# A change to a kernel

A Trainium2 kernel in Tile. Each change is traced through the code before it is run; then its result is given, and at the end why.

## The inputs

From the reference program:

~~~python
kernel_name = 'mk_xattn_ffn_d2_seqx_r8_87b434'
~~~

The reference program's inputs, by name, type and shape:

~~~text
x: float32 [32, 64, 512]
ctx_4096: float32 [32, 64, 512]
L0_xattn_Wq: float32 [512, 4096]
L0_xattn_bq: float32 [4096]
L0_xattn_Wkv: float32 [512, 2048]
L0_xattn_bkv: float32 [2048]
L0_xattn_Wo: float32 [4096, 512]
L0_xattn_bo: float32 [512]
L0_ffn_gate_w: float32 [512, 8]
L0_ffn_up_w: float32 [512, 1024]
L0_ffn_down_w: float32 [1024, 512]
L0_ffn_fc1_w: float32 [512, 256]
L0_ffn_fc2_w: float32 [256, 512]
L0_ffn_expert_w: float32 [256, 256]
L0_ffn_ln_gamma: float32 [512]
L0_ffn_ln_beta: float32 [512]
L1_xattn_wq: float32 [512, 512]
L1_xattn_wk: float32 [128, 512]
L1_xattn_wv: float32 [128, 512]
L1_xattn_wo: float32 [512, 512]
L1_xattn_ln_w: float32 [512]
L1_ffn_W_gate: float32 [512, 8]
L1_ffn_b_gate: float32 [8]
L1_ffn_W_e: float32 [8, 512, 512]
L1_ffn_b_e: float32 [8, 512]
~~~

## The kernel

This version passes the check below. Parts that the changes do not touch are left out, as marked.

~~~python
import math
from contextlib import ExitStack
import concourse.bass as bass
import concourse.tile as tile
from concourse import mybir
from concourse.masks import make_identity
from concourse._compat import with_exitstack
F32 = mybir.dt.float32
I32 = mybir.dt.int32
AF = mybir.ActivationFunctionType
ALU = mybir.AluOpType
AX = mybir.AxisListType
PSUM = bass.MemoryType.PSUM
P = 128
T = 2048
HID = 512
KT = HID // P
CH = 512
NC = T // CH
TT = CH // P
NG = 8
NE = 8
EPS = 1e-5
@with_exitstack
def layers(ctx: ExitStack, tc: tile.TileContext, a: dict, out: bass.AP):
    nc = tc.nc
    nc.scalar.preload_act_table_set("natural_log_exp_and_others")
    const = ctx.enter_context(tc.tile_pool(name="const", bufs=1))
    xpool = ctx.enter_context(tc.tile_pool(name="xres", bufs=1))
    work = ctx.enter_context(tc.tile_pool(name="work", bufs=2))
    small = ctx.enter_context(tc.tile_pool(name="small", bufs=4))
    banks = ExitStack()
    pools = {"psum": banks.enter_context(tc.tile_pool(name="psum", bufs=2, space=PSUM))}
    dram = ctx.enter_context(tc.tile_pool(name="dram", bufs=1, space=bass.MemoryType.DRAM))
    arena = xpool.tile([P, NE, KT, HID], F32, tag="arena", name="arena")
    cells = arena.rearrange("p e k n -> p (e k n)")
    def quarters(at, n):
        return cells[:, at : at + n * 512].rearrange("p (i k n) -> p i k n", k=2, n=256)
    rows_q = [quarters(0, 7), quarters(3584, 7)]
    ctx_q = [
        cells[:, at : at + KT * CH].rearrange("p (k n) -> p k n", k=KT) for at in (7168, 9216)
    ]
    wq_sums, wo_sums, o_sums = (quarters(at, 3) for at in (11264, 12800, 14336))
    up_sums = [quarters(at, 3) for at in (7168, 8704)]
    down_sums = [quarters(at, 3) for at in (0, 1536)]
    row_sums, hid_sums = quarters(3072, 4), [quarters(at, 3) for at in (11264, 12800)]
    gamma, beta = cells[:, 10240:10752], cells[:, 10752:11264]
    ctxT = [
        cells[:, at : at + KT * CH].rearrange("p (k n) -> p k n", k=KT)
        for at in (14336, 5120, 7168, 11264)
    ]
    mix_slots = [cells[:, 10240 + 512 * i : 10752 + 512 * i] for i in range(4)]
    route_rows, route_T = arena[:, 7], arena[:, 6]
    def t8(name):
        return work.tile([P, 4, 512], F32, tag="t8", name=name, bufs=4)
    def t4(name):
        return work.tile([P, 2, 512], F32, tag="t4", name=name, bufs=3)
    def t2(name):
        return work.tile([P, 512], F32, tag="t2", name=name, bufs=7)
    def ps_mm(name):
        return pools["psum"].tile(
            [P, 512], F32, tag="mm", name=name, bufs=pools.get("mm", 4)
        )
    def ps_sc(name):
        return pools["psum"].tile([P, 512], F32, tag="sc", name=name, bufs=2)
    def ps_sc2(name):
        return pools["psum"].tile([P, 2, 512], F32, tag="sc2", name=name, bufs=2)
    def ps_tr(name):
        return pools["psum"].tile([P, 512], F32, tag="tr", name=name, bufs=2)
    def accumulate(ps, pairs):
        for i, (lhsT, rhs) in enumerate(pairs):
            nc.tensor.matmul(ps, lhsT, rhs, start=(i == 0), stop=(i == len(pairs) - 1))
    def pin(ins):
        return tc.keep_in_program_order(ins)
    def accumulate_next(ps, pairs):
        for i, (lhsT, rhs) in enumerate(pairs):
            pin(
                nc.tensor.matmul(ps, lhsT, rhs, start=(i == 0), stop=(i == len(pairs) - 1))
            )
    weights = xpool.tile([P, 2, 5120], F32, tag="weights", name="weights")
    def rows(ap):
        return ap.rearrange("(k p) n -> p k n", p=P)
    def part(w, at, k, n):
        return w[:, at : at + k * n].rearrange("p (k n) -> p k n", k=k)
    def load_attn0(g, slot):
        w = weights[:, slot]
        wq, wk = part(w, 0, KT, 512), part(w, 2048, KT, P)
        wv, wo = part(w, 2560, KT, P), part(w, 3072, 4, HID)
        nc.sync.dma_start(wk, rows(a["Wkv"][:, g * P : (g + 1) * P]))
        nc.sync.dma_start(wq, rows(a["Wq"][:, g * 512 : (g + 1) * 512]))
        nc.sync.dma_start(wv, rows(a["Wkv"][:, (NG + g) * P : (NG + g + 1) * P]))
        nc.sync.dma_start(wo, rows(a["Wo"][g * 512 : (g + 1) * 512, :]))
        return wq, wk, wv, wo
    def load_up():
        w = weights[:, 0]
        up, latent = part(w, 0, KT, 1024), part(w, 4096, KT, 256)
        nc.sync.dma_start(up, rows(a["up_w"]))
        return up, latent
# ... lines 99 to 118 left out
    def load_down():
        w = weights[:, 1]
        down, fc2 = part(w, 0, 8, HID), part(w, 4096, 2, HID)
        nc.sync.dma_start(down, rows(a["down_w"]))
        nc.sync.dma_start(fc2, rows(a["fc2_w"]))
        return down, fc2
    def load_attn1():
        w = weights.rearrange("p i n -> p (i n)")
        kT = [w[:, i : i + CH] for i in (0, 512, 1024, 5632)]
        vb = [part(w, i, 8, P) for i in (1536, 2560, 3584, 4608)]
        wq, wo = part(w, 6144, KT, HID), part(w, 8192, 4, HID)
        wkv = t4("w_kv")
        wk, wv = (wkv[:, i, :].rearrange("p (k n) -> p k n", k=KT) for i in range(2))
        nc.sync.dma_start(wk, rows(a["wk1"]))
        nc.sync.dma_start(wv, rows(a["wv1"]))
        nc.sync.dma_start(wq, rows(a["wq1"]))
        nc.sync.dma_start(wo, rows(a["wo1"]))
        return wq, wk, wv, wo, kT, vb
    def load_experts(es):
        for e in es:
            nc.sync.dma_start(arena[:, e], rows(a["W_e"][e]))
    X = xpool.tile([P, NC * TT, HID], F32, tag="x", name="x")
    xs = [X[:, i, :] for i in range(NC * TT)]
    def load_ctx(c, dst):
        nc.sync.dma_start(dst, rows(a["ctxT"][:, c * CH : (c + 1) * CH]))
# ... lines 144 to 150 left out
    def constant(name, shape, src):
        t = const.tile(shape, F32, tag=name, name=name)
        nc.gpsimd.dma_start(t, src)
        return t
    def gate_columns(name, src):
        t = const.tile([P, KT, 32], F32, tag=name, name=name)
        nc.gpsimd.memset(t, 0.0)
        nc.gpsimd.dma_start(t[:, :, 0:NE], rows(src))
        return t
    ident = const.tile([P, P], F32, tag="ident", name="ident")
# ... lines 161 to 168 left out
    head_mask = const.tile([P, NG], F32, tag="head_mask", name="head_mask")
# ... lines 170 to 172 left out
        base=0, pattern=[[-16, NG]], channel_multiplier=1,
# ... lines 174 to 176 left out
        base=15, pattern=[[16, NG]], channel_multiplier=-1,
    )
    odd_mask = const.tile([P, 2], F32, tag="odd_mask", name="odd_mask")
# ... lines 180 to 182 left out
    pair_mask = const.tile([P, 32], F32, tag="pair_mask", name="pair_mask")
# ... lines 184 to 186 left out
    earlier = const.tile([P, NE, NE], F32, tag="earlier", name="earlier")
# ... lines 188 to 190 left out
        base=0, pattern=[[1, NE], [-1, NE]], channel_multiplier=0,
    )
    before = const.tile([P, P], F32, tag="before", name="before")
    nc.gpsimd.memset(before, 1.0)
    nc.gpsimd.affine_select(
        out=before, in_=before, compare_op=ALU.is_gt, fill=0.0,
        base=0, pattern=[[1, P]], channel_multiplier=-1,
    )
    ones = const.tile([P, P], F32, tag="ones", name="ones")
    nc.gpsimd.memset(ones, 1.0)
    steps = const.tile([P, 64], F32, tag="steps", name="steps")
    nc.gpsimd.iota(
        steps, pattern=[[1, 64]], base=0, channel_multiplier=0,
        allow_small_or_imprecise_dtypes=True,
    )
    GROUPS = [range(0, NC - 1), range(NC - 1, NC)]
    CAP = [len(cs) * CH for cs in GROUPS]
    NB = [2 * cap // P + NE - 1 for cap in CAP]
    xg = [dram.tile([NE * cap, HID], F32, name=f"xg{i}") for i, cap in enumerate(CAP)]
    yg = [dram.tile([nb * P, HID], F32, name=f"yg{i}") for i, nb in enumerate(NB)]
    start_row = const.tile([P, 2, NE], F32, tag="start_row", name="start_row")
    for i, cap in enumerate(CAP):
        nc.gpsimd.iota(
            start_row[:, i, :], pattern=[[cap, NE]], base=0, channel_multiplier=0,
            allow_small_or_imprecise_dtypes=True,
        )
    zero = const.tile([P, P], F32, tag="zero", name="zero")
    nc.gpsimd.memset(zero, 0.0)
    clearings = ([], [])
    waits = mybir.DependencyInfo(mybir.DependencyClass.Sync, mybir.DependencyReason.DATA)
    def clear_lists(e):
        for i, cap in enumerate(CAP):
            ins = nc.sync.dma_start(
                xg[i][e * cap : (e + 1) * cap, :].rearrange("(p m) (k n) -> p (m k) n", p=P, n=P),
                zero[:, None, :].broadcast_to([P, cap // P * KT, P]),
            )
            clearings[i].append(ins.ins)
    def gate_parts(gate, features, ps, name):
        for k in range(KT):
            rhs = features(k)
            rows32 = ps[32 * k : 32 * k + 32, :]
            if len(rhs.shape) == 3:
                rows32 = rows32.rearrange("p (i n) -> p i n", i=rhs.shape[1])
            pin(
                nc.tensor.matmul(
                    rows32, gate[:, k, :], rhs, start=True, stop=True, tile_position=(0, 32 * k)
                )
            )
        parts = t2(f"gp_{name}")
        nc.scalar.copy(parts, ps)
        return parts
    def gate_sums(parts, ps, name):
        for t in range(TT):
            s = slice(t * P, (t + 1) * P)
            pin(nc.tensor.transpose(ps[:, s], parts[:, s], ident))
        logits = small.tile([P, TT, NE], F32, tag="lg", name=f"lgs_{name}")
        pin(
            nc.vector.tensor_reduce(
                logits, ps.rearrange("p (t k e) -> p t e k", t=TT, k=KT)[:, :, 0:NE, :],
                AX.X, ALU.add,
            )
        )
        return logits
    def inv_sqrt(v, name):
        y = small.tile(v.shape, F32, tag="rsqrt", name=f"rs_{name}")
# ... lines 256 to 258 left out
        half = small.tile(v.shape, F32, tag="half", name=f"hf_{name}")
        nc.vector.tensor_scalar(half, v, -0.5, None, ALU.mult)
        u = small.tile(v.shape, F32, tag="newton", name=f"nw_{name}")
        for _ in range(3):
# ... lines 263 to 266 left out
    def row_stats(tiles, name, rms=False):
        mv = small.tile([P, len(tiles), 2], F32, tag="mv", name=f"mv_{name}")
        for t, x in enumerate(tiles):
            st = small.tile([P, 6], F32, tag="bnst", name=f"st_{name}_{t}")
            nc.vector.bn_stats(st, x)
            nc.vector.bn_aggr(mv[:, t, :], st)
        v = small.tile([P, len(tiles)], F32, tag="var", name=f"v_{name}")
        if rms:
            nc.vector.tensor_scalar(
                v, mv[:, :, 1], 1.0 + EPS, EPS * EPS, ALU.mult, ALU.add
            )
        else:
            nc.vector.tensor_scalar(v, mv[:, :, 1], EPS, None, ALU.add)
        return mv, inv_sqrt(v, name)
    def softmax(dst, ps, scale, name):
        d3 = dst.rearrange("p (g m) -> p g m", g=8)
        p3 = ps.rearrange("p (g m) -> p g m", g=8)
        mx = small.tile([P, 8], F32, tag="mx", name=f"mx_{name}")
        nc.vector.tensor_reduce(mx, p3, AX.X, ALU.max)
        nc.vector.tensor_tensor(d3, p3, mx[:, :, None].broadcast_to([P, 8, 64]), ALU.subtract)
        nc.scalar.activation(dst, dst, AF.Exp, scale=scale)
        sm = small.tile([P, 8], F32, tag="sm", name=f"sm_{name}")
        nc.vector.tensor_reduce(sm, d3, AX.X, ALU.add)
        rs = small.tile([P, 8], F32, tag="rs", name=f"rs_{name}")
        nc.vector.reciprocal(rs, sm)
        nc.vector.tensor_tensor(d3, d3, rs[:, :, None].broadcast_to([P, 8, 64]), ALU.mult)
    def chunk_stats(c, name, rms=False):
        return row_stats(xs[c * TT : (c + 1) * TT], name, rms)
    def q_heads(qT, h):
        v = qT.rearrange("p a (b n) -> p (a b) n", n=P)
        return v[:, (h // 2) * 8 : (h // 2) * 8 + 8, (h % 2) * 64 : (h % 2) * 64 + 64]
    def q_pair(qT, p, b):
        return qT.rearrange("p a (b n) -> p (a b) n", n=P)[:, p * 8 + b, :]
    def add_to_x(i, ps):
        nc.vector.tensor_tensor(xs[i], ps, xs[i], ALU.add)
    def left_sums(engine, a11, a12, a21, a22, sums):
        s1, s2, s4 = (sums[:, i] for i in range(3))
        engine.tensor_tensor(s1, a21, a22, ALU.add)
        engine.tensor_tensor(s2, s1, a11, ALU.subtract)
        engine.tensor_tensor(a21, a11, a21, ALU.subtract)
        engine.tensor_tensor(s4, a12, s2, ALU.subtract)
        return {"11": a11, "12": a12, "22": a22, "1": s1, "2": s2, "3": a21, "4": s4}
    def right_sums(engine, b11, b12, b21, b22, sums, t3=None):
        t1, t2, t4 = (sums[:, i] for i in range(3))
        t3 = b12 if t3 is None else t3
        engine.tensor_tensor(t1, b12, b11, ALU.subtract)
        engine.tensor_tensor(t2, b22, t1, ALU.subtract)
        engine.tensor_tensor(t3, b22, b12, ALU.subtract)
        engine.tensor_tensor(t4, b21, t2, ALU.subtract)
        return {"11": b11, "21": b21, "22": b22, "1": t1, "2": t2, "3": t3, "4": t4}
    def quarter(ps, pairs, first=True):
        ps = ps.rearrange("p (m n) -> p m n", m=2)
        for m in range(2):
# ... lines 320 to 329 left out
    def w_quarters(w):
        return [w[:, 2 * i : 2 * i + 2, j * 256 : (j + 1) * 256] for i in range(2) for j in range(2)]
# ... lines 332 to 353 left out
    def attn0_keys(g, c, w):
        n = f"a{g}_{c}"
        pk = ps_mm(f"pk_{n}")
        ct = ctx_q[c % 2]
        accumulate_next(pk, [(w[1][:, k, :], ct[:, k, :]) for k in range(KT)])
        kT = t2(f"kT_{n}")
        nc.scalar.activation(kT, pk, AF.Identity, bias=bkv[:, g : g + 1])
        return kT
    def attn0_values(g, c, w):
        n = f"a{g}_{c}"
        pv = ps_mm(f"pv_{n}")
        ct = ctx_q[c % 2]
        for t in range(TT):
            s = slice(t * P, (t + 1) * P)
            accumulate_next(pv[:, s], [(ct[:, k, s], w[2][:, k, :]) for k in range(KT)])
        v = t2(f"v_{n}")
        nc.vector.tensor_copy(v, pv)
        return v
# ... lines 372 to 377 left out
        def with_bias(ps, heads, name):
            u = t2(f"{name}_{n}")
            for m in range(2):
                nc.scalar.activation(
                    u[:, m * 256 : (m + 1) * 256], ps[:, m * 256 : (m + 1) * 256], AF.Identity,
                    bias=bq[:, 4 * g + 2 * heads + m : 4 * g + 2 * heads + m + 1],
                )
            return u
        def close(heads, half, ps, u):
            nc.vector.tensor_tensor(
                q5[:, heads, :, 4 * half : 4 * half + 4, :],
                ps.rearrange("p (m b q) -> p m b q", m=2, q=64),
                u.rearrange("p (m b q) -> p m b q", m=2, q=64),
                ALU.add,
            )
# ... lines 393 to 417 left out
    def attn0_scores(g, c, kT, qT):
        n = f"a{g}_{c}"
        at = t4(f"at_{n}")
        for p in range(2):
            sc = ps_sc(f"sc_{n}_{p}")
            for b in range(8):
                s = slice(b * 64, (b + 1) * 64)
                accumulate_next(sc[:, s], [(q_pair(qT, p, b), kT[:, s])])
            softmax(at[:, p, :], sc, 1.0 / math.sqrt(128), f"{n}_{p}")
        return at
    def attn0_turn(g, c, at):
        n = f"o{g}_{c}"
        atT = work.tile([P, TT, 2, P], F32, tag="t4", name=f"atT_{n}", bufs=3)
        for p in range(2):
            pt = ps_mm(f"pt_{n}_{p}").rearrange("p (t n) -> p t n", t=TT)
            for t in range(TT):
                pin(
                    nc.tensor.transpose(pt[:, t, :], at[:, p, t * P : (t + 1) * P], ident)
                )
            nc.scalar.copy(atT[:, :, p, :], pt)
        return atT
# ... lines 439 to 459 left out
        def add(tokens, half, ps):
            i = c * TT + 2 * tokens
            dst = X[:, i : i + 2, half * 256 : (half + 1) * 256]
            nc.vector.tensor_tensor(dst, ps.rearrange("p (m n) -> p m n", m=2), dst, ALU.add)
# ... lines 464 to 489 left out
    def open_visit(v):
        w = w_next
        k11, k12, k21, k22 = w_quarters(w[0])
        visits[v] = {"w": w, "q": left_sums(nc.gpsimd, k11, k21, k12, k22, wq_sums)}
# ... lines 494 to 499 left out
    for i in range(len(order) + 1):
# ... lines 501 to 513 left out
        for _ in range(3):
            next(q, None)
        for _ in range(2):
# ... lines 517 to 524 left out
        for _ in range(3):
# ... lines 526 to 528 left out
        if i % 2 == 0:
            if i > 0:
                visit["o"] = right_sums(nc.gpsimd, *w_quarters(visit["w"][3]), wo_sums)
            if i // 2 + 1 < len(visits):
                w_next = load_attn0(order[i + 2][1], (i // 2 + 1) % 2)
        else:
            if i // 2 + 1 < len(visits):
                open_visit(i // 2 + 1)
            else:
                nc.sync.dma_start(gamma, a["gamma"].broadcast_to([P, HID]))
                nc.sync.dma_start(beta, a["beta"].broadcast_to([P, HID]))
                up, latent = load_up()
                ups = []
                for j in range(2):
                    k11, k12, k21, k22 = w_quarters(up[:, :, j * 512 : (j + 1) * 512])
                    ups.append(left_sums(nc.gpsimd, k11, k21, k12, k22, up_sums[j]))
            if i % 4 == 1:
                clear_lists(i // 4)
        if i + 1 < len(order):
            cn, gn = order[i + 1]
            if cn not in rights:
                rights[cn] = attn0_in(cn)
            w = visits[(i + 1) // 2]["w"]
            kT, v = attn0_keys(gn, cn, w), attn0_values(gn, cn, w)
            if gn == NG - 1 and cn + 2 < NC:
                load_ctx(cn + 2, ctx_q[cn % 2])
    down, fc2 = load_down()
# ... lines 556 to 588 left out
    def ffn_route(c, parts):
        n = f"f{c}"
        logits = gate_sums(parts, ps_sc(f"lg_{n}"), n)
        top = small.tile([P, TT, NE], F32, tag="top", name=f"top_{n}")
        for t in range(TT):
            nc.vector.max(top[:, t, :], logits[:, t, :])
        rw = small.tile([P, TT], F32, tag="rw", name=f"rw_{n}")
        nc.vector.tensor_tensor(rw, top[:, :, 0], top[:, :, 1], ALU.add)
        return rw
# ... lines 598 to 610 left out
    def ffn_up(c, right):
        hs = [t8(f"hs_f{c}_{j}").rearrange("p i (k n) -> p i k n", k=2) for j in range(2)]
        def half(j):
            n, left = f"f{c}_{j}", ups[j]
            def keep(ps, name):
                u = t2(f"{name}_{n}")
                nc.scalar.copy(u, ps)
                return u
            def close(block, ps, u):
                h = hs[j][:, block].rearrange("p k n -> p (k n)")
                nc.vector.tensor_tensor(h, ps, u, ALU.add)
                nc.scalar.activation(h, h, AF.Relu)
                nc.gpsimd.tensor_tensor(h, h, h, ALU.mult)
# ... lines 624 to 649 left out
        for _ in range(7):
# ... lines 651 to 663 left out
        def both(left, right):
            return [(lefts[j][left], downs[j][right]) for j in range(2)]
        def add(tokens, half, ps):
            dst = s8[:, 2 * tokens : 2 * tokens + 2, half * 256 : (half + 1) * 256]
            nc.vector.tensor_tensor(dst, ps.rearrange("p (m n) -> p m n", m=2), dst, ALU.add)
# ... lines 669 to 715 left out
    pools["psum"] = banks.enter_context(tc.tile_pool(name="psum1", bufs=2, space=PSUM))
    pools["mm"] = 2
    key_slots = bo
    def attn1_keys(c):
        n = f"k{c}"
        pk = ps_mm(f"pk_{n}")
        accumulate_next(pk, [(wk1[:, k, :], ctxT[c][:, k, :]) for k in range(KT)])
        nc.scalar.copy(kT1[c], pk)
        pv = ps_mm(f"pv_{n}")
        for t in range(TT):
            s = slice(t * P, (t + 1) * P)
            accumulate_next(pv[:, s], [(ctxT[c][:, k, s], wv1[:, k, :]) for k in range(KT)])
        v, swapped = t2(f"v_{n}"), t2(f"vs_{n}")
        nc.scalar.copy(v, pv)
        nc.sync.dma_start(swapped[0:64, :], v[64:128, :])
        nc.sync.dma_start(swapped[64:128, :], v[0:64, :])
        return v, swapped
    def attn1_blocks(c, v, swapped):
        for r in range(2):
            half = slice(64 * r, 64 * r + 64)
            for i in range(2):
# ... lines 737 to 744 left out
                )
    def norm_row(c, t, stats, h, i=None):
        mv, rstd = stats
        i = t if i is None else i
        pin(
            nc.vector.tensor_scalar(
                h, xs[c * TT + t], mv[:, i, 0:1], rstd[:, i : i + 1], ALU.subtract, ALU.mult
            )
        )
    def turn_row(t, h, res, name):
        pt = ps_tr(f"pt_{name}_{t}").rearrange("p (k n) -> p k n", k=KT)
        for k in range(KT):
            pin(
                nc.tensor.transpose(pt[:, k, :], h[:, k * P : (k + 1) * P], ident)
            )
        nc.scalar.copy(res[:, :, t * P : (t + 1) * P], pt)
    def attn1_mask(c, b):
        i = (c * 8 + b) % 4
        kb = key_slots[:, i * P : (i + 1) * P]
        pin(
            nc.gpsimd.tensor_tensor(
                kb.rearrange("p (r m) -> p r m", r=2),
                kT1[c][:, None, b * 64 : (b + 1) * 64].broadcast_to([P, 2, 64]),
                odd_mask[:, :, None].broadcast_to([P, 2, 64]),
                ALU.mult,
            )
        )
        return kb
    def attn1_scores(c, b, qT, kb):
        n = f"b{c}_{b}"
        at = t4(f"at_{n}").rearrange("p u (i n) -> p (u i) n", i=2)
# ... lines 776 to 782 left out
        for u in range(2):
            s4 = sc[u][:, :, 0:256].rearrange("p i (g m) -> p i g m", m=64)
            a4 = at[:, 2 * u : 2 * u + 2, :].rearrange("p i (g m) -> p i g m", m=64)
            mx = small.tile([P, 2, 4], F32, tag="mx", name=f"mx_{n}_{u}")
# ... lines 787 to 807 left out
    def attn1_mix(c, b, atT, oT):
# ... lines 809 to 828 left out
        pin(
            nc.gpsimd.tensor_tensor(
                oT[:, :, (b % 2) * 64 : (b % 2) * 64 + 64],
                z.rearrange("p (j q) -> p j q", j=4), t.rearrange("p (j q) -> p j q", j=4),
                ALU.mult,
            )
        )
    def attn1_out(k, oT, halves):
        for i in halves:
            pp = ps_mm(f"pp_{k}_{i}")[:, 0:256]
            ss = slice(256 * i, 256 * i + 256)
            accumulate_next(pp, [(oT[:, j, :], wo1[:, j, ss]) for j in range(4)])
            x = xs[k][:, ss]
            nc.vector.tensor_tensor(x, pp, x, ALU.add)
    def attn1_queries(c, rT, qT, j, halves):
        for i in halves:
            pq = ps_mm(f"pq_b{c}_{j}_{i}")[:, 0:256]
            ss = slice(256 * i, 256 * i + 256)
            accumulate_next(
                pq, [(wq1[:, k, j * P : (j + 1) * P], rT[:, k, ss]) for k in range(KT)]
            )
            nc.scalar.copy(
                q_heads(qT, j)[:, 4 * i : 4 * i + 4], pq.rearrange("p (b q) -> p b q", q=64)
            )
    counts, slots = {}, {}
    def route_parts(c, fT):
        n = f"e{c}"
        return gate_parts(gate1, lambda k: fT[:, k, :], ps_tr(f"gp_{n}"), n)
    def route_keep(c, parts):
        n = f"e{c}"
        logits = gate_sums(parts, ps_tr(f"lg_{n}"), n)
        pin(
            nc.vector.tensor_tensor(
                logits, logits, b_gate[:, None, :].broadcast_to([P, TT, NE]), ALU.add
            )
        )
        rank = small.tile([P, TT, NE], F32, tag="rank", name=f"rank_{n}", bufs=2)
        shape = [P, TT, NE, NE]
        other = logits[:, :, None, :].broadcast_to(shape)
        own = logits[:, :, :, None].broadcast_to(shape)
        tmp = t2(f"cmp_{n}").rearrange("p (i t e f) -> p i t e f", i=2, t=TT, e=NE)
# ... lines 870 to 879 left out
        keep = small.tile([P, TT, NE], F32, tag="keep", name=f"keep_{n}")
        pin(nc.vector.tensor_scalar(keep, rank, 1.5, None, ALU.is_lt))
        return keep
    def route_places(c, keep):
# ... lines 884 to 889 left out
        tot = small.tile([P, 2, TT, NE], F32, tag="tot", name=f"tot_{n}", bufs=2)
        pin(nc.vector.tensor_copy(tot, cnt[:, 0:64].rearrange("p (i t e) -> p i t e", i=2, t=TT)))
        run = small.tile([P, TT + 1, NE], F32, tag="run", name=f"run_{n}", bufs=2)
        if i in counts:
            pin(nc.vector.tensor_copy(run[:, 0, :], counts[i]))
        else:
            pin(nc.vector.memset(run[:, 0, :], 0.0))
        for t in range(TT):
            pin(nc.vector.tensor_tensor(run[:, t + 1, :], run[:, t, :], tot[:, 1, t, :], ALU.add))
        counts[i] = run[:, TT, :]
        pos = small.tile([P, TT, NE], F32, tag="pos", name=f"pos_{n}")
        pin(nc.vector.tensor_tensor(pos, tot[:, 0], run[:, 0:TT, :], ALU.add))
        slots[c] = (pos, keep)
        return chosen(pos, keep, start_row[:, i, :], n)
    scatters = ([], [])
    def route_row(c, h, at, t, r):
        i = 0 if c in GROUPS[0] else 1
        ins = pin(
            nc.gpsimd.indirect_dma_start(
                out=xg[i],
                out_offset=bass.IndirectOffsetOnAxis(ap=at[:, r, t : t + 1], axis=0),
                in_=h[:, t, :],
                in_offset=None,
            )
        )
        for other in scatters[i]:
            tc.declare_no_dep(ins.ins, other, reason="rows of a list are distinct")
        for clearing in clearings[i]:
            tc.add_manual_dep(ins.ins, clearing.name, waits, reason="cleared before")
        scatters[i].append(ins.ins)
    def chosen(pos, keep, offset, name):
        q = small.tile([P, TT, NE], F32, tag="q", name=f"q_{name}", bufs=2)
        pin(nc.vector.tensor_tensor(q, pos, offset[:, None, :].broadcast_to([P, TT, NE]), ALU.add))
        pin(nc.vector.tensor_tensor(q, q, keep, ALU.mult))
        two = small.tile([P, 2, TT], F32, tag="two", name=f"two_{name}", bufs=2)
        pin(nc.vector.tensor_reduce(two[:, 1, :], q, AX.X, ALU.max))
        pin(nc.vector.tensor_reduce(two[:, 0, :], q, AX.X, ALU.add))
        pin(nc.vector.tensor_tensor(two[:, 0, :], two[:, 0, :], two[:, 1, :], ALU.subtract))
        at = small.tile([P, 2, TT], I32, tag=f"at_{name}", name=f"at_{name}", bufs=1)
        pin(nc.vector.tensor_copy(at, two))
        return at
    def close_lists(i):
        n = f"l{i}"
        top = CAP[i] // P
        lst = small.tile([P, 3, NE], F32, tag="lst", name=f"lst_{n}", bufs=2)
        cmp = small.tile([P, NE, 12], F32, tag="cmp", name=f"cmp_{n}", bufs=1)
        pin(nc.vector.tensor_scalar(lst[:, 2, :], counts[i], 1.0 / P, None, ALU.mult))
        pin(
            nc.vector.tensor_tensor(
                cmp[:, :, 0:top],
                lst[:, 2, :, None].broadcast_to([P, NE, top]),
                steps[:, None, 0:top].broadcast_to([P, NE, top]),
                ALU.is_gt,
            )
        )
        pin(nc.vector.tensor_reduce(lst[:, 0, :], cmp[:, :, 0:top], AX.X, ALU.add))
        pin(
            nc.vector.tensor_tensor(
                cmp[:, :, 0:NE], lst[:, 0, None, :].broadcast_to([P, NE, NE]), earlier, ALU.mult
            )
        )
        pin(nc.vector.tensor_reduce(lst[:, 1, :], cmp[:, :, 0:NE], AX.X, ALU.add))
        pin(nc.vector.tensor_tensor(lst[:, 2, :], lst[:, 0, :], lst[:, 1, :], ALU.add))
        nb = NB[i]
        own = small.tile([1, 32, NE], F32, tag="own", name=f"own_{n}", bufs=1)[:, 0:nb, :]
        blk = small.tile([1, 4, 32], F32, tag="blk", name=f"blk_{n}", bufs=1)[:, :, 0:nb]
        pin(
            nc.vector.tensor_tensor(
                own,
                lst[0:1, 2, None, :].broadcast_to([1, nb, NE]),
                steps[0:1, 0:nb, None].broadcast_to([1, nb, NE]),
                ALU.is_le,
            )
        )
        pin(nc.vector.tensor_reduce(blk[:, 0, :], own, AX.X, ALU.add))
        pin(nc.vector.tensor_scalar(blk[:, 0, :], blk[:, 0, :], float(NE - 1), None, ALU.min))
        pin(
            nc.vector.tensor_tensor(
                own, own, lst[0:1, 0, None, :].broadcast_to([1, nb, NE]), ALU.mult
            )
        )
        pin(nc.vector.tensor_reduce(blk[:, 1, :], own, AX.X, ALU.add))
        pin(nc.vector.tensor_tensor(blk[:, 1, :], steps[0:1, 0:nb], blk[:, 1, :], ALU.subtract))
        pin(
            nc.vector.tensor_scalar(
                blk[:, 1, :], blk[:, 1, :], float(top - 1), float(P), ALU.min, ALU.mult
            )
        )
        pin(nc.vector.tensor_scalar(blk[:, 2, :], blk[:, 0, :], float(CAP[i]), None, ALU.mult))
        pin(nc.vector.tensor_tensor(blk[:, 1, :], blk[:, 1, :], blk[:, 2, :], ALU.add))
        bi = small.tile([1, 2, 32], I32, tag="bi", name=f"bi_{n}", bufs=2)[:, :, 0:nb]
        pin(nc.vector.tensor_copy(bi, blk[:, 0:2, :]))
        return bi, lst
    def token_rows(i, lst):
        n = f"l{i}"
        off = small.tile([P, NE], F32, tag="off", name=f"off_{n}", bufs=1)
        pin(nc.vector.tensor_scalar(off, lst[:, 1, :], float(P), None, ALU.mult))
        return [chosen(*slots[c], off, f"{n}_{c}") for c in GROUPS[i]]
    def load_rows(i, j0, bi):
        xr = t8(f"xr_{i}_{j0}")
        for j in range(j0, min(j0 + 4, NB[i])):
            v = nc.values_load(
                bi[0:1, 1, j : j + 1], engines=[mybir.EngineType.SP],
                min_val=0, max_val=NE * CAP[i] - P,
                skip_runtime_bounds_check_because="an expert's list and a block within it",
            )
            load = nc.sync.dma_start(xr[:, j - j0, :], xg[i][bass.ds(v, P), :])
            for ins in scatters[i]:
                tc.add_manual_dep(load.ins, ins.name, waits, reason="all rows are written")
        return xr
    def block_turn(i, j, xr):
        pt = ps_tr(f"px_{i}_{j}").rearrange("p (k n) -> p k n", k=KT)
        for k in range(KT):
            pin(
                nc.tensor.transpose(pt[:, k, :], xr[:, j % 4, k * P : (k + 1) * P], ident)
            )
        xT = t2(f"xT_{i}_{j}").rearrange("p (k n) -> p k n", k=KT)
        nc.scalar.copy(xT, pt)
        return xT
    def block_expert(i, j, xT, bi):
        n = f"{i}_{j}"
        v = [
            nc.values_load(
                bi[0:1, 0, j : j + 1], engines=[e], min_val=0, max_val=NE - 1,
                skip_runtime_bounds_check_because="a count of lists, cut at NE - 1",
            )
            for e in (mybir.EngineType.PE, mybir.EngineType.DVE)
        ]
        py = ps_mm(f"py_{n}")
        flat = arena.rearrange("p e k n -> p (e k) n")
        accumulate_next(
            py, [(xT[:, k, :], flat[:, bass.ds(v[0] * KT + k, 1), :]) for k in range(KT)]
        )
        y = t2(f"y_{n}")
        pin(nc.vector.tensor_tensor(y, py, be1[:, bass.ds(v[1], 1), :], ALU.add))
        nc.scalar.activation(y, y, AF.Relu, scale=0.5)
        nc.scalar.dma_start(yg[i][j * P : (j + 1) * P, :], y)
    def gather(i, u, t, at, ys):
        for r in range(2):
            nc.gpsimd.indirect_dma_start(
                out=ys[:, r, :],
                out_offset=None,
                in_=yg[i],
                in_offset=bass.IndirectOffsetOnAxis(ap=at[u][:, r, t : t + 1], axis=0),
            )
    def combine(c, t, ys):
        x = xs[c * TT + t]
        pin(nc.vector.tensor_tensor(ys[:, 0, :], ys[:, 0, :], ys[:, 1, :], ALU.add))
        pin(nc.vector.tensor_tensor(x, x, ys[:, 0, :], ALU.add))
        nc.sync.dma_start(out[(c * TT + t) * P : (c * TT + t + 1) * P, :], x)
    for k in range(KT):
        nc.scalar.activation(wq1[:, k, :], wq1[:, k, :], AF.Copy, scale=ln_w[:, k : k + 1])
    prep = {}
    def rows_step(c, t0):
        n = f"b{c}"
        if t0 == 0:
            prep["rT", c] = t8(f"rT_{n}")
        prep["hb", c, t0] = [t2(f"h_{n}_{t}") for t in (t0, t0 + 1)]
        for i in range(2):
            norm_row(c, t0 + i, prep["stats", c], prep["hb", c, t0][i])
    def turn_step(c, t0):
        for i in range(2):
            turn_row(t0 + i, prep["hb", c, t0][i], prep["rT", c], f"b{c}")
    def route_step(c, step):
        n = f"e{c}"
        if step in ("rows0", "rows2"):
            t0 = int(step[-1])
            if t0 == 0:
                prep["h"] = route_rows if c < NC - 2 else t8(f"h_{n}")
            stats = row_stats([xs[c * TT + t0 + i] for i in range(2)], f"{n}_{t0}")
            for i in range(2):
                norm_row(c, t0 + i, stats, prep["h"][:, t0 + i, :], i)
        elif step in ("turn0", "turn2"):
            t0 = int(step[-1])
            if t0 == 0:
                prep["fT"] = route_T if c < NC - 2 else t8(f"fT_{n}")
            for t in (t0, t0 + 1):
                turn_row(t, prep["h"][:, t, :], prep["fT"], n)
        elif step == "logits":
            prep["parts"] = route_parts(c, prep["fT"])
        elif step == "ranks":
            prep["keep"] = route_keep(c, prep["parts"])
        elif step == "places":
            at = route_places(c, prep["keep"])
            sends.extend((c, prep["h"], at, t, r) for t in range(TT) for r in range(2))
    sends, lists, kb, ats = [], [], {}, {}
    vs = [attn1_keys(0)]
# ... lines 1077 to 1079 left out
    for b in range(2):
        kb[b] = attn1_mask(0, b)
    vs.append(attn1_keys(1))
    attn1_blocks(0, *vs[0])
    prep["stats", 1] = chunk_stats(1, "b1", rms=True)
    prep["qT", 0] = t8("qT_b0")
    for j in range(4):
        attn1_queries(0, prep["rT", 0], prep["qT", 0], j, (0, 1))
    rows_step(1, 0)
    vs.append(attn1_keys(2))
    attn1_blocks(1, *vs[1])
    turn_step(1, 0)
    rows_step(1, 2)
    vs.append(attn1_keys(3))
    turn_step(1, 2)
    load_experts(range(5))
    be1 = weights[:, 0, 0 : NE * HID].rearrange("p (e n) -> p e n", e=NE)
    ROUTE = {
        0: ["rows0"], 1: ["turn0"], 3: ["rows2"], 4: ["turn2"], 5: ["logits"], 6: ["ranks", "places"]
    }
    ROUTE_LAST = {0: ["rows0"], 1: ["turn0"], 2: ["turn2"], 3: ["logits"], 4: ["ranks", "places"]}
    mixes = {}
    def mix_slot(k):
        if k % 4 == 0 and k // 4 == NC - 1:
            last = t8("mix_last")
            mixes.update({k + i: last[:, i, :] for i in range(4)})
        return mixes.get(k, mix_slots[k % 4]).rearrange("p (j q) -> p j q", j=4)
    oTs = {}
    NI = 8 * NC
    for i in range(NI + 1):
# ... lines 1110 to 1140 left out
        if i > 0:
            if i % 2 == 1:
                oTs[i // 2] = mix_slot(i // 2)
            attn1_mix(*divmod(i - 1, 8), atT, oTs[(i - 1) // 2])
        if i > 2:
            k = (i - 3) // 2
            if c == NC - 1 and b > 0 or c == NC:
                if i % 2 == 1:
                    attn1_out(k, oTs.pop(k), (0, 1))
            else:
                attn1_out(k, oTs[k], (1 - i % 2,))
        if c == NC - 1 and b == 1:
            route_step(c - 1, "rows2")
        if c == NC - 1 and b == 6:
            lists.append([*close_lists(0)])
        for _ in range(2):
            if sends:
                route_row(*sends.pop(0))
        if c == NC - 1 and b == 1:
            load_experts(range(5, NE))
    blocks = [(0, j) for j in range(NB[0])] + [(1, j) for j in range(NB[1])]
    assert not sends
    first, xr, turned, done, waiting = NB[0], {}, None, 0, []
    between = {
        1: ["rows0"], 2: ["rows2"], 4: ["turn0"], 5: ["turn2"], 6: ["logits"], 7: ["ranks"],
        9: ["places"],
    }
    for m in range(len(blocks) + 1):
        xT = turned
        if m < len(blocks):
            i, j = blocks[m]
            if j % 4 == 0:
                xr[i] = load_rows(i, j, lists[i][0])
            turned = block_turn(i, j, xr[i])
            if m == 0:
                attn1_out(NC * TT - 1, oTs.pop(NC * TT - 1), (0, 1))
        if m > 0:
            il, jl = blocks[m - 1]
            block_expert(il, jl, xT, lists[il][0])
        for step in between.get(m, ()):
            route_step(NC - 1, step)
        if sends:
            route_row(*sends.pop(0))
        if m == 13:
            lists.append([*close_lists(1)])
        elif m == 15:
            rows_of = [token_rows(i, lists[i][1]) for i in range(2)]
        if m > first + 2 and done < len(GROUPS[0]) * TT:
            u, t = divmod(done, TT)
            ys = t4(f"ys_{u}_{t}")
            gather(0, u, t, rows_of[0], ys)
            waiting.append((GROUPS[0][u], t, ys))
            done += 1
        while waiting and (len(waiting) > 2 or m == len(blocks)):
            combine(*waiting.pop(0))
    ys = [t8(f"ys_{t}") for t in range(2)]
    for t in range(TT):
        gather(1, 0, t, rows_of[1], ys[t // 2][:, 2 * (t % 2) : 2 * (t % 2) + 2, :])
    for t in range(TT):
        combine(NC - 1, t, ys[t // 2][:, 2 * (t % 2) : 2 * (t % 2) + 2, :])
def kernel(
    x, ctx_4096, L0_xattn_Wq, L0_xattn_bq, L0_xattn_Wkv, L0_xattn_bkv, L0_xattn_Wo,
    L0_xattn_bo, L0_ffn_gate_w, L0_ffn_up_w, L0_ffn_down_w, L0_ffn_fc1_w, L0_ffn_fc2_w,
    L0_ffn_expert_w, L0_ffn_ln_gamma, L0_ffn_ln_beta, L1_xattn_wq, L1_xattn_wk, L1_xattn_wv,
    L1_xattn_wo, L1_xattn_ln_w, L1_ffn_W_gate, L1_ffn_b_gate, L1_ffn_W_e, L1_ffn_b_e,
):
    import numpy as np
    import concourse.bacc as bacc
    from concourse.bass_utils import run_bass_kernel_spmd
    laid = {
        "x": x.reshape(T, HID),
        "ctxT": ctx_4096.reshape(T, HID).T,
        "Wq": L0_xattn_Wq,
        "bqT": L0_xattn_bq.reshape(32, P).T,
        "Wkv": L0_xattn_Wkv,
        "bkvT": L0_xattn_bkv.reshape(16, P).T,
        "Wo": L0_xattn_Wo,
        "bo": L0_xattn_bo.reshape(1, HID),
        "gate_w": L0_ffn_gate_w,
        "up_w": L0_ffn_up_w,
        "down_w": L0_ffn_down_w,
        "fc1_w": L0_ffn_fc1_w,
        "fc2_w": L0_ffn_fc2_w,
        "expert_w": L0_ffn_expert_w,
        "gamma": L0_ffn_ln_gamma.reshape(1, HID),
        "beta": L0_ffn_ln_beta.reshape(1, HID),
        "wq1": L1_xattn_wq.reshape(NG, 4, 16, HID).transpose(3, 1, 0, 2).reshape(HID, HID),
        "wk1": L1_xattn_wk.T,
        "wv1": L1_xattn_wv.T,
        "wo1": L1_xattn_wo.reshape(HID, NG, 4, 16).transpose(2, 1, 3, 0).reshape(HID, HID),
        "ln_wT": L1_xattn_ln_w.reshape(KT, P).T,
        "W_gate": L1_ffn_W_gate,
        "b_gate": L1_ffn_b_gate.reshape(1, NE),
        "W_e": L1_ffn_W_e,
        "b_e": L1_ffn_b_e,
    }
    nc = bacc.Bacc("TRN2", target_bir_lowering=False, num_devices=1)
    arrays, aps = {}, {}
    for name, v in laid.items():
        v = np.ascontiguousarray(v)
        arrays[f"in_{name}"] = v
        aps[name] = nc.dram_tensor(
            f"in_{name}", v.shape, mybir.dt.from_np(v.dtype), kind="ExternalInput"
        ).ap()
    out = nc.dram_tensor("out_0", (T, HID), F32, kind="ExternalOutput").ap()
    with tile.TileContext(nc) as tc:
        layers(tc, aps, out)
    r = run_bass_kernel_spmd(nc, [arrays], core_ids=[0])
    return r.results[0]["out_0"].reshape(x.shape)
~~~

## The check

Each version is built for the chip and then run in the instruction-level simulator with its race detector on. The run must end, and the outputs must be finite and agree with the reference within bounds. A version can fail by a data race, a semaphore race, a deadlock, NaN or inf, wrong values, a read of memory that it has not written, or a refusal by the build. The simulator fills memory that was never written with NaN and refuses most reads of bytes that still belong to an earlier tile. Tile gives a tile its slot at its first write; tiles of one tag take their slots in the order in which the code first writes them, while other ready work may be reordered; a deadlock over slots is found when the kernel is built.

## Change 1, to the kernel above

~~~diff
--- before.py
+++ after.py
@@ -20,6 +20,7 @@
 TT = CH // P
 NG = 8
 NE = 8
+ROW = HID + 4
 EPS = 1e-5
 @with_exitstack
 def layers(ctx: ExitStack, tc: tile.TileContext, a: dict, out: bass.AP):
@@ -49,10 +50,14 @@
         cells[:, at : at + KT * CH].rearrange("p (k n) -> p k n", k=KT)
         for at in (14336, 5120, 7168, 11264)
     ]
-    mix_slots = [cells[:, 10240 + 512 * i : 10752 + 512 * i] for i in range(4)]
-    route_rows, route_T = arena[:, 7], arena[:, 6]
+    mix_slots = [cells[:, 10224 + 512 * i : 10736 + 512 * i] for i in range(4)]
+    route_T = cells[:, 12272:14320].rearrange("p (k n) -> p k n", k=KT)
+    route_rows = cells[:, 14320:16384].rearrange("p (t n) -> p t n", n=ROW)
+    def list_rows(name):
+        return work.tile([P, 4, ROW], F32, tag="t8", name=name, bufs=4)
     def t8(name):
-        return work.tile([P, 4, 512], F32, tag="t8", name=name, bufs=4)
+        t = list_rows(name).rearrange("p i n -> p (i n)")
+        return t[:, 0:2048].rearrange("p (i n) -> p i n", i=4)
     def t4(name):
         return work.tile([P, 2, 512], F32, tag="t4", name=name, bufs=3)
     def t2(name):
@@ -206,23 +211,32 @@
     GROUPS = [range(0, NC - 1), range(NC - 1, NC)]
     CAP = [len(cs) * CH for cs in GROUPS]
     NB = [2 * cap // P + NE - 1 for cap in CAP]
-    xg = [dram.tile([NE * cap, HID], F32, name=f"xg{i}") for i, cap in enumerate(CAP)]
-    yg = [dram.tile([nb * P, HID], F32, name=f"yg{i}") for i, nb in enumerate(NB)]
+    xg = [dram.tile([NE * cap + P, ROW], F32, name=f"xg{i}") for i, cap in enumerate(CAP)]
     start_row = const.tile([P, 2, NE], F32, tag="start_row", name="start_row")
     for i, cap in enumerate(CAP):
         nc.gpsimd.iota(
             start_row[:, i, :], pattern=[[cap, NE]], base=0, channel_multiplier=0,
             allow_small_or_imprecise_dtypes=True,
         )
-    zero = const.tile([P, P], F32, tag="zero", name="zero")
-    nc.gpsimd.memset(zero, 0.0)
+    QUARTER = ROW // 4
+    empty = const.tile([P, QUARTER], F32, tag="empty", name="empty")
+    def empty_rows(i):
+        nc.gpsimd.memset(empty, 0.0)
+        at = HID - 3 * QUARTER
+        nc.gpsimd.iota(
+            empty[:, at : at + 1].bitcast(I32), pattern=[[0, 1]], base=GROUPS[1 - i][0] * CH,
+            channel_multiplier=1,
+        )
     clearings = ([], [])
     waits = mybir.DependencyInfo(mybir.DependencyClass.Sync, mybir.DependencyReason.DATA)
-    def clear_lists(e):
-        for i, cap in enumerate(CAP):
+    def clear_list(i, e):
+        if e == 0:
+            empty_rows(i)
+        rows_of = xg[i][e * CAP[i] :, :]
+        for m in range(CAP[i] // P + (e == NE - 1)):
             ins = nc.sync.dma_start(
-                xg[i][e * cap : (e + 1) * cap, :].rearrange("(p m) (k n) -> p (m k) n", p=P, n=P),
-                zero[:, None, :].broadcast_to([P, cap // P * KT, P]),
+                rows_of[m * P : (m + 1) * P, :].rearrange("p (k n) -> p k n", n=QUARTER),
+                empty[:, None, :].broadcast_to([P, 4, QUARTER]),
             )
             clearings[i].append(ins.ins)
     def gate_parts(gate, features, ps, name):
@@ -542,8 +556,8 @@
                 for j in range(2):
                     k11, k12, k21, k22 = w_quarters(up[:, :, j * 512 : (j + 1) * 512])
                     ups.append(left_sums(nc.gpsimd, k11, k21, k12, k22, up_sums[j]))
-            if i % 4 == 1:
-                clear_lists(i // 4)
+        if 8 <= i < 24:
+            clear_list(i // 16, i % 8)
         if i + 1 < len(order):
             cn, gn = order[i + 1]
             if cn not in rights:
@@ -840,6 +854,8 @@
             accumulate_next(pp, [(oT[:, j, :], wo1[:, j, ss]) for j in range(4)])
             x = xs[k][:, ss]
             nc.vector.tensor_tensor(x, pp, x, ALU.add)
+            if i == 1:
+                nc.sync.dma_start(out[k * P : (k + 1) * P, :], xs[k])
     def attn1_queries(c, rT, qT, j, halves):
         for i in halves:
             pq = ps_mm(f"pq_b{c}_{j}_{i}")[:, 0:256]
@@ -850,7 +866,7 @@
             nc.scalar.copy(
                 q_heads(qT, j)[:, 4 * i : 4 * i + 4], pq.rearrange("p (b q) -> p b q", q=64)
             )
-    counts, slots = {}, {}
+    counts = {}
     def route_parts(c, fT):
         n = f"e{c}"
         return gate_parts(gate1, lambda k: fT[:, k, :], ps_tr(f"gp_{n}"), n)
@@ -899,7 +915,6 @@
         counts[i] = run[:, TT, :]
         pos = small.tile([P, TT, NE], F32, tag="pos", name=f"pos_{n}")
         pin(nc.vector.tensor_tensor(pos, tot[:, 0], run[:, 0:TT, :], ALU.add))
-        slots[c] = (pos, keep)
         return chosen(pos, keep, start_row[:, i, :], n)
     scatters = ([], [])
     def route_row(c, h, at, t, r):
@@ -961,36 +976,30 @@
                 ALU.is_le,
             )
         )
-        pin(nc.vector.tensor_reduce(blk[:, 0, :], own, AX.X, ALU.add))
-        pin(nc.vector.tensor_scalar(blk[:, 0, :], blk[:, 0, :], float(NE - 1), None, ALU.min))
+        pin(nc.vector.tensor_reduce(blk[:, 0, :], own[:, :, 0 : NE - 1], AX.X, ALU.add))
         pin(
             nc.vector.tensor_tensor(
                 own, own, lst[0:1, 0, None, :].broadcast_to([1, nb, NE]), ALU.mult
             )
         )
-        pin(nc.vector.tensor_reduce(blk[:, 1, :], own, AX.X, ALU.add))
+        pin(nc.vector.tensor_reduce(blk[:, 1, :], own[:, :, 0 : NE - 1], AX.X, ALU.add))
         pin(nc.vector.tensor_tensor(blk[:, 1, :], steps[0:1, 0:nb], blk[:, 1, :], ALU.subtract))
         pin(
             nc.vector.tensor_scalar(
-                blk[:, 1, :], blk[:, 1, :], float(top - 1), float(P), ALU.min, ALU.mult
+                blk[:, 1, :], blk[:, 1, :], float(top), float(P), ALU.min, ALU.mult
             )
         )
         pin(nc.vector.tensor_scalar(blk[:, 2, :], blk[:, 0, :], float(CAP[i]), None, ALU.mult))
         pin(nc.vector.tensor_tensor(blk[:, 1, :], blk[:, 1, :], blk[:, 2, :], ALU.add))
         bi = small.tile([1, 2, 32], I32, tag="bi", name=f"bi_{n}", bufs=2)[:, :, 0:nb]
         pin(nc.vector.tensor_copy(bi, blk[:, 0:2, :]))
-        return bi, lst
-    def token_rows(i, lst):
-        n = f"l{i}"
-        off = small.tile([P, NE], F32, tag="off", name=f"off_{n}", bufs=1)
-        pin(nc.vector.tensor_scalar(off, lst[:, 1, :], float(P), None, ALU.mult))
-        return [chosen(*slots[c], off, f"{n}_{c}") for c in GROUPS[i]]
+        return bi
     def load_rows(i, j0, bi):
-        xr = t8(f"xr_{i}_{j0}")
+        xr = list_rows(f"xr_{i}_{j0}")
         for j in range(j0, min(j0 + 4, NB[i])):
             v = nc.values_load(
                 bi[0:1, 1, j : j + 1], engines=[mybir.EngineType.SP],
-                min_val=0, max_val=NE * CAP[i] - P,
+                min_val=0, max_val=NE * CAP[i],
                 skip_runtime_bounds_check_because="an expert's list and a block within it",
             )
             load = nc.sync.dma_start(xr[:, j - j0, :], xg[i][bass.ds(v, P), :])
@@ -1006,7 +1015,7 @@
         xT = t2(f"xT_{i}_{j}").rearrange("p (k n) -> p k n", k=KT)
         nc.scalar.copy(xT, pt)
         return xT
-    def block_expert(i, j, xT, bi):
+    def block_expert(i, j, xT, bi, xr):
         n = f"{i}_{j}"
         v = [
             nc.values_load(
@@ -1022,21 +1031,18 @@
         )
         y = t2(f"y_{n}")
         pin(nc.vector.tensor_tensor(y, py, be1[:, bass.ds(v[1], 1), :], ALU.add))
-        nc.scalar.activation(y, y, AF.Relu, scale=0.5)
-        nc.scalar.dma_start(yg[i][j * P : (j + 1) * P, :], y)
-    def gather(i, u, t, at, ys):
-        for r in range(2):
+        nc.scalar.activation(y, y, AF.Relu, scale=xr[:, j % 4, HID + 1 : HID + 2])
+        pin(
             nc.gpsimd.indirect_dma_start(
-                out=ys[:, r, :],
-                out_offset=None,
-                in_=yg[i],
-                in_offset=bass.IndirectOffsetOnAxis(ap=at[u][:, r, t : t + 1], axis=0),
-            )
-    def combine(c, t, ys):
-        x = xs[c * TT + t]
-        pin(nc.vector.tensor_tensor(ys[:, 0, :], ys[:, 0, :], ys[:, 1, :], ALU.add))
-        pin(nc.vector.tensor_tensor(x, x, ys[:, 0, :], ALU.add))
-        nc.sync.dma_start(out[(c * TT + t) * P : (c * TT + t + 1) * P, :], x)
+                out=out,
+                out_offset=bass.IndirectOffsetOnAxis(
+                    ap=xr[:, j % 4, HID : HID + 1].bitcast(I32), axis=0
+                ),
+                in_=y,
+                in_offset=None,
+                compute_op=ALU.add,
+            )
+        )
     for k in range(KT):
         nc.scalar.activation(wq1[:, k, :], wq1[:, k, :], AF.Copy, scale=ln_w[:, k : k + 1])
     prep = {}
@@ -1055,10 +1061,16 @@
         if step in ("rows0", "rows2"):
             t0 = int(step[-1])
             if t0 == 0:
-                prep["h"] = route_rows if c < NC - 2 else t8(f"h_{n}")
+                prep["h"] = route_rows if c < NC - 2 else list_rows(f"h_{n}")
+            h = prep["h"][:, t0 : t0 + 2, :]
+            nc.gpsimd.iota(
+                h[:, :, HID : HID + 1].bitcast(I32), pattern=[[P, 2], [0, 1]],
+                base=(c * TT + t0) * P, channel_multiplier=1,
+            )
+            nc.gpsimd.memset(h[:, :, HID + 1 :], 0.5)
             stats = row_stats([xs[c * TT + t0 + i] for i in range(2)], f"{n}_{t0}")
             for i in range(2):
-                norm_row(c, t0 + i, stats, prep["h"][:, t0 + i, :], i)
+                norm_row(c, t0 + i, stats, prep["h"][:, t0 + i, 0:HID], i)
         elif step in ("turn0", "turn2"):
             t0 = int(step[-1])
             if t0 == 0:
@@ -1092,7 +1104,7 @@
     rows_step(1, 2)
     vs.append(attn1_keys(3))
     turn_step(1, 2)
-    load_experts(range(5))
+    load_experts(range(4))
     be1 = weights[:, 0, 0 : NE * HID].rearrange("p (e n) -> p e n", e=NE)
     ROUTE = {
         0: ["rows0"], 1: ["turn0"], 3: ["rows2"], 4: ["turn2"], 5: ["logits"], 6: ["ranks", "places"]
@@ -1152,15 +1164,15 @@
         if c == NC - 1 and b == 1:
             route_step(c - 1, "rows2")
         if c == NC - 1 and b == 6:
-            lists.append([*close_lists(0)])
+            lists.append(close_lists(0))
         for _ in range(2):
             if sends:
                 route_row(*sends.pop(0))
         if c == NC - 1 and b == 1:
-            load_experts(range(5, NE))
+            load_experts(range(4, NE))
     blocks = [(0, j) for j in range(NB[0])] + [(1, j) for j in range(NB[1])]
     assert not sends
-    first, xr, turned, done, waiting = NB[0], {}, None, 0, []
+    xr, turned = {}, None
     between = {
         1: ["rows0"], 2: ["rows2"], 4: ["turn0"], 5: ["turn2"], 6: ["logits"], 7: ["ranks"],
         9: ["places"],
@@ -1170,34 +1182,19 @@
         if m < len(blocks):
             i, j = blocks[m]
             if j % 4 == 0:
-                xr[i] = load_rows(i, j, lists[i][0])
-            turned = block_turn(i, j, xr[i])
+                xr[i, j // 4] = load_rows(i, j, lists[i])
+            turned = block_turn(i, j, xr[i, j // 4])
             if m == 0:
                 attn1_out(NC * TT - 1, oTs.pop(NC * TT - 1), (0, 1))
         if m > 0:
             il, jl = blocks[m - 1]
-            block_expert(il, jl, xT, lists[il][0])
+            block_expert(il, jl, xT, lists[il], xr[il, jl // 4])
         for step in between.get(m, ()):
             route_step(NC - 1, step)
         if sends:
             route_row(*sends.pop(0))
         if m == 13:
-            lists.append([*close_lists(1)])
-        elif m == 15:
-            rows_of = [token_rows(i, lists[i][1]) for i in range(2)]
-        if m > first + 2 and done < len(GROUPS[0]) * TT:
-            u, t = divmod(done, TT)
-            ys = t4(f"ys_{u}_{t}")
-            gather(0, u, t, rows_of[0], ys)
-            waiting.append((GROUPS[0][u], t, ys))
-            done += 1
-        while waiting and (len(waiting) > 2 or m == len(blocks)):
-            combine(*waiting.pop(0))
-    ys = [t8(f"ys_{t}") for t in range(2)]
-    for t in range(TT):
-        gather(1, 0, t, rows_of[1], ys[t // 2][:, 2 * (t % 2) : 2 * (t % 2) + 2, :])
-    for t in range(TT):
-        combine(NC - 1, t, ys[t // 2][:, 2 * (t % 2) : 2 * (t % 2) + 2, :])
+            lists.append(close_lists(1))
 def kernel(
     x, ctx_4096, L0_xattn_Wq, L0_xattn_bq, L0_xattn_Wkv, L0_xattn_bkv, L0_xattn_Wo,
     L0_xattn_bo, L0_ffn_gate_w, L0_ffn_up_w, L0_ffn_down_w, L0_ffn_fc1_w, L0_ffn_fc2_w,
~~~

### Trace

1. The hunks in order.
 - `ROW = HID + 4` gives 516.
 - `mix_slots`, `route_T`, `route_rows` move inside `arena`. Tag `t8` now has shape `[P, 4, ROW]`, and `t8()` returns its first 2048 columns.
 - `xg` gains P rows and 4 columns, and `yg` goes. `empty` replaces `zero`, and `clear_list(i, e)` issues one DMA per 128 rows.
 - Clearing moves to `8 <= i < 24`.
 - `attn1_out` stores `xs[k]` to `out` when `i == 1`.
 - `slots` and `token_rows` go. `close_lists` sums over `NE - 1` experts, clamps at `top`, and returns `bi` alone.
 - `load_rows` fetches 516 columns, with `max_val` NE*CAP.
 - `block_expert` scales by a column of `xr` and adds into `out` by an indirect DMA. `gather` and `combine` go.
 - `route_step` writes token ids and 0.5 into `h`.
 - Experts load as 0..3, then 4..7.
 - `xr` is keyed by `(i, j // 4)`, and the final combine loops go.

2. Arena bounds. It has 8*4*512 = 16384 columns. The mix slots run from 10224 to 10224+2048 = 12272, `route_T` from 12272 to 14320, and `route_rows` from 14320 to 16384, which is 4*516 = 2064 columns. They are disjoint. Expert 4 spans 8192..10240, so slot 0 now overlaps its last 16 columns. Does an early load clash? `load_experts(range(4))` stops at 8192, so expert 4 is left to the second call, at i=25.

3. The second load at i=25. Are mix slots or route rows still live? `attn1_out` with k=11 is the last user of `mix_slots`, and it comes earlier in the same trip. From k=12 `mix_slot` uses `mix_last`. For chunk 1, "places" at b=6 is i=22, so eight sends at two per trip fall at 22, 23, 24, 25, and the send loop stands above `load_experts(range(4, NE))`. Chunk 0's sends fall at i=14..17. Rows 0 and 1 go at 14 and 15, before chunk 1's `rows0` at i=16, and rows 2 and 3 go before `rows2` at i=19. These are tracked overlaps within one tile, in the right order.

4. The cleared rows. QUARTER is 129 and `at = 512 - 387 = 125`. Repeated four times, the id lands at columns 125, 254, 383 and 512. Column 512 is HID, as wanted. The other three are feature columns holding the integer bits 0..1663, which are tiny subnormal floats and not NaN. Column 513 is position 126 of the last quarter, which is 0, so an empty row has scale 0. Clearing runs list 0 at i=8..15 with e=0..7, and list 1 at i=16..23. With CAP 1536 there are 12 DMAs per e and 13 for e=7, reaching row 12416 = 8*1536+128, the end of the tensor. The rewrite of `empty` at i=16 follows reads that Tile tracks.

5. Are indices repeated inside one accumulating DMA? The Trainium skill's DMA page says a repeated destination row keeps just one addend. Group 0's real tokens are 0..1535 and its empty rows name 1536+p; group 1's are 1536..2047 and its empty rows name 0+p. Blocks begin at multiples of 128, so the p of each empty row is its row within the block. A token appears once in an expert's list. Every block therefore names 128 distinct rows.

6. Is a block processed twice? Adding makes repetition harmful, where the old gather did not mind. Summing `own[:, :, 0 : NE - 1]` gives an expert index 0..7 and the block count before it. For a surplus j, the expert is 7 and the local block is beyond its count. It is either an untouched cleared block of list 7 or, clamped at `top`, row 7*CAP+CAP = NE*CAP, the extra cleared block. No real block repeats. `max_val=NE * CAP[i]` admits it, and v+P is the tensor's row count. NB is 31 and 15, enough for every partial last block.

7. The extra block is never scattered into, so who orders its load after clearing? Each load depends on every scatter of that list, and each scatter on every entry of `clearings[i]`. The chain holds. All scatters of list 0 are issued by i=31: chunk 2's "places" at b=4 gives 28..31.

8. Who writes columns 512 and 513 of `h`? `nc.gpsimd.iota` gives `(c*TT+t0)*P + 128*t + p`, the token number, and the memset fills 513..515 with 0.5. `norm_row` fills 0..511, so `h[:, t, :]` is fully written before `route_row`. `turn_row` and `block_turn` read just the first 512 columns.

9. Base values in `out`. Is every row stored with both halves done? At i=3 and 4, k=0 takes half 0 then 1. At i=24, k=10 takes half 1. At i=25, 27, 29, 31, k=11..14 take both, and k=15 comes at m=0. The store sits under `i == 1`, always the later half. No printed later line writes `xs`. Every store precedes, in code, the first `block_expert` at m=1, so even zero-adds of list 0 into rows 1536..1663 come after their store.

10. Ordering on `out`. The skill warns that an accumulate beside another access of the same bytes loses data unless the earlier semaphore is awaited. `pin` orders issue only. Does a data edge exist? No `declare_no_dep` covers these scatters, unlike `route_row`, whose explicit exemption shows that overlapping indirect DRAM writes are otherwise ordered. Here every scatter names the whole `out`, so Tile's WAW edges serialise them and place them after the stores. `out` is an external tensor rather than a pool tile; the printed lines show no exemption for it, so this stays the residual risk.

11. Slots of `t8`, four. In the last phase the first writes are xr_0_0 (m=0), h_e3 (m=1), xr_0_4 then fT_e3 (m=4), xr_0_8 (m=8). xr_0_0 is last used by block 3's scatter at m=4, so the m=8 load has a slot. h_e3 ends with the sends at m=9..16, and fT_e3 at m=6. Keying `xr` by `j // 4` keeps the previous group for `block_expert` at m=4, 8 and so on, as needed. `y` in `t2`, with seven slots, frees when its scatter completes; nothing it waits on comes later. No cycle.

12. Operands. The accumulate is on GpSimd, where the skill puts it. The scale is a `[P, 1]` fp32 column in SBUF, the index an int32 view of the same width, and dtypes match. Space grows by 4*64 bytes in `t8` and little in `const`, while `off` and four `at_l*` tags go; the total cannot be formed from printed lines.

13. Left-out lines: those of `attn1_mix`, `route_places` and others are unchanged by the diff, with no guess made. Weighing: indices, clearing, surplus blocks, stores and slots all close. The riskiest new access is the accumulating scatter into `out`, closed by default write-after-write tracking without any `declare_no_dep`. The forecast is that it passes.

Verdict before the run: it passes the check (chance of passing: 75 in 100).

### Result

The version passed the check. It also gave the right result on a Trainium2 chip.

## Why change 1 passed

A near version produced NaN or inf:

~~~text
NonfiniteError: xg1_140 has 10836 nan elements, 16.40625%
~~~

From that version to this one (the hunks that bear on the fault; 6 others are left out):

~~~diff
--- before.py
+++ after.py
@@ -557,8 +557,6 @@
                     k11, k12, k21, k22 = w_quarters(up[:, :, j * 512 : (j + 1) * 512])
                     ups.append(left_sums(nc.gpsimd, k11, k21, k12, k22, up_sums[j]))
-            for e in (range(i - 9, i - 7) if 9 <= i < 17 else ()):
-                clear_list(0, e)
-            if 21 <= i < 29:
-                clear_list(1, i - 21)
+        if 8 <= i < 24:
+            clear_list(i // 16, i % 8)
         if i + 1 < len(order):
             cn, gn = order[i + 1]
~~~

The place most easily broken is the clearing of every row a block load may fetch. `load_rows` fetches 128 rows with `xg[i][bass.ds(v, P), :]`, and a list's last block is rarely full. The unscattered tail must therefore already hold `empty`.

The passing line is `if 8 <= i < 24:` with `clear_list(i // 16, i % 8)`, level with the even/odd test. It runs on every trip, so i=8..15 clears e=0..7 of list set 0 and i=16..23 clears e=0..7 of set 1.

In the near version `if 21 <= i < 29:` stands one level deeper, in the branch that only odd i enters. `clear_list(1, i - 21)` then runs for i=21, 23, 25, 27, so e=0, 2, 4, 6 only. Set 0 escaped, since `range(i - 9, i - 7)` clears two lists per odd trip.

The message fits: 10836 = 21*516, and 16.40625% of 128 rows is 21. One block of `xg1` had 21 whole rows never written, likely the tail of an odd expert's list; the message does not name which. The deciding rule, from the check, is that never-written memory is NaN.

The trace in hindsight. Step 4 decided it: it ran the clearing by hand, "i=8..15 with e=0..7, and list 1 at i=16..23", and step 7 added the order from clearing to scatter to load. The pass settles step 10's doubt about write-after-write edges on `out` for the simulator, and the right result on the chip agrees for that run. Step 3's send trips and step 7's 28..31 rest partly on left-out loop lines that call `route_step`; step 10's tracking of `out` was an inference from the absence of an exemption.

To carry over. When per-expert clearing is moved into a software-pipelined loop, list the (list, expert) pairs really reached, counting the parity branch that encloses the call, and compare them with every row a full-block load can fetch.
